# A change to a kernel

A Trainium2 kernel in Tile for eight cores. Each change is traced through the code before it is run; then its result is given, and at the end why.

## The inputs

From the reference program:

~~~python
kernel_name = 'mk_prb_d1_jaxref_r8_1e1753'
~~~

The reference program's inputs, by name, type and shape, before any split over the cores:

~~~text
L0_attn_X: bfloat16 [2, 2048, 128]
L0_attn_Wq: bfloat16 [4, 128, 128]
L0_attn_Wk: bfloat16 [4, 128, 128]
L0_attn_Wv: bfloat16 [4, 128, 128]
L0_attn_Wg: bfloat16 [4, 128, 128]
L0_attn_Wo: bfloat16 [4, 128, 128]
L0_attn_W1: bfloat16 [4, 128, 256]
L0_attn_W2: bfloat16 [4, 256, 128]
L0_attn_ln_scale: bfloat16 [128]
L0_attn_ln_bias: bfloat16 [128]
L0_attn_gn_scale: bfloat16 [4, 128]
L0_attn_gn_bias: bfloat16 [4, 128]
L0_ffn_wg: bfloat16 [128, 8]
L0_ffn_W1: bfloat16 [8, 128, 512]
L0_ffn_b1: bfloat16 [8, 512]
L0_ffn_W2: bfloat16 [8, 512, 128]
L0_ffn_b2: bfloat16 [8, 128]
~~~

## The kernel

This version passes the check below. Parts that the changes do not touch are left out, as marked.

~~~python
import numpy as np
import ml_dtypes
from concourse import mybir
import concourse.bass as bass
F32 = mybir.dt.float32
F16 = mybir.dt.float16
I32 = mybir.dt.int32
BF = mybir.dt.bfloat16
ALU = mybir.AluOpType
ACT = mybir.ActivationFunctionType
AX = mybir.AxisListType
L, D, F, H, DH = 4, 128, 256, 8, 16
E, FE = 8, 512
EPS = 1e-5
CAP = int(4096 / 8 * 1.25) + 1
SLOTS = 128
NB, U = 4, 2
NU = NB // U
MAGIC = float(0x5F3759DF)
def input_shard_spec():
    return {"L0_attn_X": ("core_a", ("core_b", "hbm"), None)}
def _tables():
# ... lines 23 to 71 left out
def kernel(tc, ins, outs):
# ... lines 73 to 80 left out
    I = {k[3:]: v for k, v in ins.items()}
    V, A, P, T, S = nc.vector, nc.scalar, nc.gpsimd, nc.tensor, nc.sync
    grp = [list(range(8))]
    with tc.sbuf_pool(name="const", bufs=1) as cp, tc.sbuf_pool(name="work", bufs=2) as wp, \
            tc.psum_pool(name="px", bufs=1) as px, tc.psum_pool(name="pw", bufs=3) as pw, \
            tc.psum_pool(name="pm", bufs=1) as pmo:
        def bank(dt=F32):
            return pw.tile([128, 512 if dt == F32 else 1024], dt, tag="w", name="w")
        def mbank(dt=F32):
            return pmo.tile([128, 512 if dt == F32 else 1024], dt, tag="m", name="m")
        def mm(o, lhsT, rhs, start, stop=True):
            return T.matmul(o, lhsT=lhsT, rhs=rhs, start=start, stop=stop, skip_group_check=True)
        x = cp.tile([128, NB, D], BF, name="x")
        S.dma_start(out=x[:], in_=I["attn_X"][0].rearrange("(j p) d -> p j d", p=128))
        cb = cp.tile([128, 5, 128], BF, name="cb")
        vecb = cp.tile([128, 2 + 2 * L], BF, name="vecb")
        wqkv = cp.tile([128, L, 384], BF, name="wqkv")
        wg = cp.tile([128, L, D], BF, name="wg")
        wo = cp.tile([128, L, D], BF, name="wo")
        w1 = cp.tile([128, L, F], BF, name="w1")
        w2 = cp.tile([128, L, 2, D], BF, name="w2")
        rot = cp.tile([128, 2, 2, NB, 128], BF, name="rot")
        cf = cp.tile([128, 80], F32, name="cf")
        wgm = cp.tile([128, E], BF, name="wgm")
        sel = cp.tile([8, E, 128], BF, name="sel")
        b1r = cp.tile([E, FE], BF, name="b1r")
        b2r = cp.tile([E, D], BF, name="b2r")
        w1m = cp.tile([128, E, FE], BF, name="w1m")
        w2m = cp.tile([128, E, 4, D], BF, name="w2m")
        pid = S.partition_id()
        def ld(eng, dst, src):
            eng.dma_start(out=dst, in_=src)
        def ld_l(eng, dst, name, ls):
            eng.dma_start(out=dst, in_=I["attn_" + name][ls].rearrange("l d f -> d l f"))
        dw = cp.tile([128, 8, 128], BF, name="dw")
# ... lines 116 to 140 left out
        def late_loads():
            ld(A, sel[:], sel_d[:, :, :])
            ld(A, b1r[:], I["ffn_b1"][:, :])
            ld(A, b2r[:], I["ffn_b2"][:, :])
            for g in range(2):
                es = slice(4 * g, 4 * g + 4)
                ld(A, w1m[:, es], I["ffn_W1"][es].rearrange("e d f -> d e f"))
            for g in range(2):
                es = slice(4 * g, 4 * g + 4)
                ld(A, w2m[:, es], I["ffn_W2"][es].rearrange("e (c p) d -> p e c d", c=4))
        ident, tri, bdm, ones, perm = (cb[:, i] for i in range(5))
        wtab, prior, par, keyc, pcol, e128 = (cf[:, a:b] for a, b in ((0, 8), (8, 16), (16, 18), (18, 26), (26, 34), (34, 42)))
        par32 = cf[:, 48:80]
        class Filler:
            def __init__(self, gen):
                self.gen, self.open, self.done, self.held = gen, set(), set(), None
            def step(self):
                if self.held is not None:
                    if self.held not in self.open:
                        return False
                    self.held = None
                try:
                    m = next(self.gen)
                except StopIteration:
                    self.gen = iter(())
                    self.done.add("end")
                    return False
                if m:
                    k, v = m
                    if k == "gate" and v not in self.open:
                        self.held = v
                    elif k == "done":
                        self.done.add(v)
                return True
            def drain(self, mark):
                while mark not in self.done:
                    assert self.step() or mark in self.done, mark
        def run(gens, pace=1):
            gens = list(gens)
            while gens:
                for g in list(gens):
                    try:
                        next(g)
                    except StopIteration:
                        gens.remove(g)
                for _ in range(pace):
                    fill.step()
        nhalf = cp.tile([128, NB], F32, name="nhalf")
        zz = cp.tile([128, 256], BF, name="zz")
        warm = cp.tile([128, 1], F32, name="warm")
        st = cp.tile([128, NB, 6], F32, name="st0")
        mv = cp.tile([128, NB, 2], F32, name="mv0")
        ve = cp.tile([128, NB], F32, name="ve0")
        r0 = cp.tile([128, NB], F32, name="r0")
        v01 = cp.tile([128, NB], F32, name="v01")
        r01 = cp.tile([128, NB], F32, name="r01")
        xh0 = cp.tile([128, NB, D], BF, name="xh0")
        vec = cp.tile([128, 2 + 2 * L], F32, name="vec")
        lns, lnb = vec[:, 0:1], vec[:, 1:2]
        iota_i = cp.tile([128, E * SLOTS], I32, name="iota_i")
        iota = cp.tile([128, E * SLOTS], F16, name="iota")
        wv = wqkv[:, :, 256:384].rearrange("p l (h v) -> p l h v", h=H)
        vm = cp.tile([128, L, H], F32, name="vm")
        wos = cp.tile([128, L, 2, D], BF, name="wos")
        wsum = cp.tile([128, L, 2], F32, name="wsum")
        wrow = cp.tile([128, L, 4], BF, name="wrow")
        w2s = cp.tile([128, L, 2], F32, name="w2s")
        wot = cp.tile([128, L, 2, D], F32, name="wot")
        xn = cp.tile([128, NB, D], BF, name="xn")
        base = cp.tile([128, NB, D], F32, name="base")
        mean = [cp.tile([128, U], F32, name=f"mean{u}") for u in range(NU)]
        xt = [px.tile([128, U, D], F32, name=f"xres{u}") for u in range(NU)]
        xres = [t[:] for t in xt]
        bb = [px.tile([128, 512], F32, name=f"bb{u}") for u in range(NU)]
        keep = {}
        W = U * 128
        G = U * H
        def prep_v(l):
            V.tensor_reduce(vm[:, l], wv[:, l], axis=AX.X, op=ALU.add)
            yield
            V.tensor_scalar(vm[:, l], vm[:, l], 1.0 / DH, None, ALU.mult)
            yield
            V.tensor_tensor(wv[:, l], wv[:, l], vm[:, l].unsqueeze(2).to_broadcast([128, H, DH]), ALU.subtract)
            yield
        def prep_o(l):
            for k in range(2):
                A.activation(wot[:, l, k], wo[:, l], ACT.Copy, scale=vec[:, 2 + k * L + l:3 + k * L + l], accum_out=wsum[:, l, k:k + 1])
                yield
            if l < L - 1:
                for k in range(2):
                    wj = wp.tile([128, D], BF, name="wj")
                    A.activation(wj[:], w2[:, l, k], ACT.Copy, accum_out=w2s[:, l, k:k + 1])
                    yield
            V.tensor_scalar(wsum[:, l], wsum[:, l], 1.0 / D, None, ALU.mult)
            yield
            V.tensor_tensor(wos[:, l], wot[:, l], wsum[:, l].unsqueeze(2).to_broadcast([128, 2, D]), ALU.subtract)
            yield
            V.tensor_copy(wrow[:, l, 0:2], wsum[:, l])
            yield
            if l < L - 1:
                V.tensor_scalar(w2s[:, l], w2s[:, l], 1.0 / D, None, ALU.mult)
                yield
                V.tensor_tensor(w2[:, l], w2[:, l], w2s[:, l].unsqueeze(2).to_broadcast([128, 2, D]), ALU.subtract)
                yield
                V.tensor_copy(wrow[:, l, 2:4], w2s[:, l])
                yield
        def rms_steps(u, k):
            X = xres[u]
            ss = wp.tile([128, 3], F32, name="ss", bufs=4)
            s6 = wp.tile([128, 6], F32, name="s6", bufs=4)
            sj = wp.tile([128, D], BF, name="sj")
            A.activation(sj[:], X[:, 1], ACT.Square, scale=float(D) ** -0.5, accum_out=ss[:, 2:3])
            V.bn_stats(s6[:], X[:, 0])
            yield
            V.bn_aggr(ss[:, 0:2], s6[:])
            yield
            v1 = wp.tile([128, U], F32, name="v1", bufs=4)
            V.tensor_scalar(v1[:], ss[:, 1:3], EPS, None, ALU.add)
            yield
            rr = wp.tile([128, U], F32, name="rr", bufs=4)
            P.tensor_tensor(rr[:], v1[:], nhalf[:, 0:U], ALU.pow)
            yield
            xh = wp.tile([128, U, D], BF, name="xh", bufs=3)
            V.tensor_tensor(xh[:], X, rr[:].unsqueeze(2).to_broadcast([128, U, D]), ALU.mult)
            k["xh"] = xh
            yield
        def transposed_steps(u, k, xh, tp):
            tb = tp.bitcast(BF)
            for i in range(U):
                T.transpose(tb[:, 128 * i:128 * i + 128], xh[:, i], ident)
            yield
            t = wp.tile([128, W], BF, name="lnT", bufs=4)
            if u == 0:
                A.activation(t[:], tb[:, 0:W], ACT.Identity, bias=lnb, scale=lns)
            else:
                V.tensor_scalar(t[:], tb[:, 0:W], lns, lnb, ALU.mult, ALU.add)
            k["lnT"] = t
            yield
        def rotate(eng, i, u, qkv):
            js = slice(U * u, U * u + U)
            ra = wp.tile([128, U, 128], BF, name=f"ra{i}", bufs=3)
            rb = wp.tile([128, U, 128], BF, name=f"rb{i}", bufs=3)
            src = qkv[:, :, 128 * i:128 * i + 128]
            eng.tensor_tensor(ra[:], src, rot[:, i, 0, js], ALU.mult)
            eng.tensor_tensor(rb[:].rearrange("p j (a s) -> p (j a) s", s=2), src.rearrange("p j (a s) -> p j a s", s=2)[:, :, :, ::-1],
                              rot[:, i, 1, js].rearrange("p j (a s) -> p (j a) s", s=2), ALU.mult)
            return ra, rb
        def a1_first(l, u):
            k = keep[l, u] = {}
            if l == 0:
                xh = xh0[:, U * u:U * u + U]
            else:
                yield from rms_steps(u, k)
                xh = k["xh"]
            k["tq"] = bank()
            yield from transposed_steps(u, k, xh, k["tq"][:, 256:384])
            kv = bb[u][:].rearrange("p (j f) -> p j f", j=U)
            k["kv"], k["ln"] = kv, k["lnT"]
            for i in range(U):
                mm(kv[:, i], k["lnT"][:, 128 * i:128 * i + 128], wqkv[:, l, 128:384], True)
            k["qkv"] = wp.tile([128, U, 384], BF, name="qkv", bufs=4)
            yield
        def a1_rest(l):
            ks = [keep[l, u] for u in range(NU)]
            sp = keep[l, "sp"] = bank()
            for u, k in enumerate(ks):
                for i in range(U):
                    mm(k["tq"][:, 128 * i:128 * i + 128], k["ln"][:, 128 * i:128 * i + 128], wqkv[:, l, 0:128], True)
            for u, k in enumerate(ks):
                A.activation(k["qkv"][:, :, 128:256], k["kv"][:, :, 0:128], ACT.Copy)
                k["rk"] = rotate(V, 1, u, k["qkv"])
            yield
            for u, k in enumerate(ks):
                A.activation(k["qkv"][:, :, 256:384], k["kv"][:, :, 128:256], ACT.Copy)
                for g in range(4):
                    rows = slice(32 * g, 32 * g + 32)
                    for i in range(U):
                        for a in range(2):
                            mm(sp[rows, 384:416], k["rk"][a][:, i, rows], k["qkv"][:, i, 256 + 32 * g:288 + 32 * g],
                               u == 0 and i == 0 and a == 0, u == NU - 1 and i == U - 1 and a == 1)
            se_ = wp.tile([128, 32], BF, name="se_")
            V.tensor_tensor(se_[:], sp[:, 384:416], par32, ALU.mult)
            keep[l, "se"] = se_
            yield
        def a2(l):
            ks = [keep[l, u] for u in range(NU)]
            sp = keep[l, "sp"]
            for u in (1, 0):
                A.activation(ks[u]["qkv"][:, :, 0:128], ks[u]["tq"][:, 0:W].rearrange("p (j f) -> p j f", j=U), ACT.Copy)
            ks[1]["rq"] = rotate(V, 0, 1, ks[1]["qkv"])
            ks[0]["rq"] = rotate(P, 0, 0, ks[0]["qkv"])
            yield
            for u in range(NU):
                k = ks[u]
                k["qT"] = wp.tile([128, W], BF, name="qT", bufs=3)
                k["kT"] = wp.tile([128, 2, W], BF, name="kT", bufs=3)
                for i in range(U):
                    for a in range(2):
                        mm(bb[u][:, W + 128 * i:W + 128 * i + 128], k["rk"][a][:, i], ident, a == 0, a == 1)
                A.activation(k["kT"][:, 0], bb[u][:, W:2 * W], ACT.Copy, scale=par[:, 0:1])
                V.tensor_scalar(k["kT"][:, 1], bb[u][:, W:2 * W], par[:, 1:2], None, ALU.mult)
                yield
            for b in range(NB - 1):
                for i in range(b + 1):
                    kk = ks[i // U]
                    for a in range(2):
                        mm(sp[:, 128 * b:128 * b + 128], kk["rk"][a][:, i % U], kk["qkv"][:, i % U, 256:384], i == 0 and a == 0, i == b and a == 1)
            for u in (1, 0):
                k = ks[u]
                for i in range(U):
                    for a in range(2):
                        mm(bb[u][:, 128 * i:128 * i + 128], k["rq"][a][:, i], ident, a == 0, a == 1)
                A.activation(k["qT"][:], bb[u][:, 0:W], ACT.Copy)
                if u == 1:
                    sm = keep[l, "sm"] = wp.tile([128, NB - 1, 128], BF, name="sm", bufs=2)
                    V.tensor_tensor(sm[:], sp[:, 0:384].rearrange("p (b f) -> p b f", b=NB - 1), bdm.unsqueeze(1).to_broadcast([128, NB - 1, 128]), ALU.mult)
                yield
            for u in range(NU):
                k = ks[u]
                gp = bank()
                mm(gp[:, 0:W], wg[:, l], k["ln"][:], True)
                th = wp.tile([128, W], BF, name="th")
                A.activation(th[:], gp[:, 0:W], ACT.Tanh, scale=0.5)
                k["gT"] = wp.tile([128, W], BF, name="gT", bufs=4)
                V.scalar_tensor_tensor(k["gT"][:], th[:], 1.0, gp[:, 0:W], ALU.add, ALU.mult)
                yield
            todo = []
            def av(u, g, am):
                k = ks[u]
                for i in range(U):
                    for e in range(2):
                        h = 2 * g + e
                        mm(bb[u][:, 128 * i + 16 * h:128 * i + 16 * h + 16], am[:, 2 * i + e], k["qkv"][:, i, 256 + 16 * h:272 + 16 * h], k.setdefault("first", True), False)
                        k["first"] = False
            for g0 in (0, 2):
                for u in (1, 0):
                    for g in (g0, g0 + 1):
                        k = ks[u]
                        at = bank()
                        rows = slice(32 * g, 32 * g + 32)
                        for i in range(U):
                            for e in range(2):
                                c = 256 * i + 128 * e
                                mm(at[:, c:c + 128], k["kT"][rows, e, 128 * i:128 * i + 128], k["qT"][rows, 128 * i:128 * i + 128], True)
                        am = wp.tile([128, 2 * U, 128], BF, name=f"am{g}", bufs=2)
                        if g % 2 == 0:
                            V.tensor_tensor(am[:], at[:].rearrange("p (a n) -> p a n", n=128), tri.unsqueeze(1).to_broadcast([128, 2 * U, 128]), ALU.mult)
                        else:
                            ar = wp.tile([128, 2 * U, 128], BF, name=f"ar{g}", bufs=2)
                            A.activation(ar[:], at[:].rearrange("p (a n) -> p a n", n=128), ACT.Copy)
                            P.affine_select(am[:], ar[:], pattern=[[0, 2 * U], [1, 128]], compare_op=ALU.is_ge, fill=0.0, base=0, channel_multiplier=-1)
                        todo.append((u, g, am))
                        if len(todo) > 3:
                            av(*todo.pop(0))
                        yield
            for t in todo:
                av(*t)
            for u in (1, 0):
                for i in range(U):
                    j = U * u + i
                    if j:
                        mm(bb[u][:, 128 * i:128 * i + 128], ks[u]["qT"][:, 128 * i:128 * i + 128], sm[:, j - 1], False, False)
            yield
        def cross_state(l, ev):
            s0p = bank()
            for r in range(8):
                mm(s0p[:, 0:32], dw[:, r], ev[:, r], r == 0, r == 7)
            s0 = wp.tile([128, 128], BF, name="s0")
            V.tensor_tensor(s0[:].rearrange("p (g f) -> p g f", g=4), s0p[:, 0:32].unsqueeze(1).to_broadcast([128, 4, 32]), bdm.rearrange("p (g f) -> p g f", g=4), ALU.mult)
            keep[l, "s0"] = s0
            yield
        def stage_b(l, u):
            k = keep[l, u]
            y, qT, gT, s0 = bb[u], k["qT"], k["gT"], keep[l, "s0"]
            X = xres[u]
            for i in range(U):
                sl = slice(128 * i, 128 * i + 128)
                mm(y[:, sl], qT[:, sl], s0[:], False)
            yield
            sq = wp.tile([128, W], F32, name="sq")
            A.activation(sq[:], y[:, 0:W], ACT.Square)
            yield
            gv = wp.tile([128, G], F32, name="gv")
            V.tensor_reduce(gv[:], sq[:].rearrange("p (a v) -> p a v", v=DH), axis=AX.X, op=ALU.add)
            yield
            V.tensor_scalar(gv[:], gv[:], 1.0 / DH, EPS, ALU.mult, ALU.add)
            yield
            gy = wp.tile([128, G], F32, name="gy")
            gt = wp.tile([128, G], F32, name="gt")
            V.tensor_scalar(gy[:].bitcast(I32), gv[:].bitcast(I32), -0.5, MAGIC, ALU.mult, ALU.add)
            yield
            for _ in range(2):
                V.tensor_tensor(gt[:], gy[:], gy[:], ALU.mult)
                yield
                V.scalar_tensor_tensor(gt[:], gt[:], -0.5, gv[:], ALU.mult, ALU.mult)
                yield
                V.scalar_tensor_tensor(gy[:], gt[:], 1.5, gy[:], ALU.add, ALU.mult)
                yield
            yn = wp.tile([128, W], BF, name="yn")
            V.tensor_tensor(yn[:].rearrange("p (a v) -> p a v", v=DH), y[:, 0:W].rearrange("p (a v) -> p a v", v=DH), gy[:].unsqueeze(2).to_broadcast([128, G, DH]), ALU.mult)
            yield
            ytp = y[:, 256:384].bitcast(BF)
            for i in range(U):
                T.transpose(ytp[:, 128 * i:128 * i + 128], yn[:, 128 * i:128 * i + 128], ident)
            for i in range(U):
                mm(X[:, i], gT[:, 128 * i:128 * i + 128], wos[:, l, 1], False, False)
            yield
            yg = wp.tile([128, W], BF, name="yg")
            V.tensor_tensor(yg[:], ytp[:, 0:W], gT[:], ALU.mult)
            yield
            for i in range(U):
                mm(X[:, i], yg[:, 128 * i:128 * i + 128], wos[:, l, 0], False)
            yield
            if l == L - 1:
                for i in range(U):
                    sl = slice(128 * i, 128 * i + 128)
                    mm(y[:, i:i + 1], gT[:, sl], wrow[:, l, 1:2], i == 0, False)
                    mm(y[:, i:i + 1], yg[:, sl], wrow[:, l, 0:1], False)
            yield from rms_steps(u, k)
            if l == L - 1:
                V.tensor_tensor(mean[u][:], mean[u][:], y[:, 0:U], ALU.add)
                js = slice(U * u, U * u + U)
                V.tensor_tensor(base[:, js], base[:, js], mean[u][:].unsqueeze(2).to_broadcast([128, U, D]), ALU.add)
            yield from transposed_steps(u, k, k["xh"], y[:, 384:512])
            for c in range(2):
                mm(y[:, W * c:W * c + W], w1[:, l, 128 * c:128 * c + 128], k["lnT"][:], True)
            yield
            hT = wp.tile([128, 2, W], BF, name="hT", bufs=3)
            A.activation(hT[:].rearrange("p c w -> p (c w)"), y[:, 0:2 * W], ACT.Gelu_apprx_tanh)
            yield
            for i in range(U):
                for c in range(2):
                    mm(X[:, i], hT[:, c, 128 * i:128 * i + 128], w2[:, l, c], False, c == 1)
            yield
            if l < L - 1:
                k["mt"] = (gT, yg, hT)
        def means(l):
            for u in range(NU):
                gT, yg, hT = keep[l, u]["mt"]
                mt = mbank()
                for i in range(U):
                    sl = slice(128 * i, 128 * i + 128)
                    mm(mt[:, i:i + 1], gT[:, sl], wrow[:, l, 1:2], i == 0, False)
                    mm(mt[:, i:i + 1], yg[:, sl], wrow[:, l, 0:1], False, False)
                    for c in range(2):
                        mm(mt[:, i:i + 1], hT[:, c, sl], wrow[:, l, 2 + c:3 + c], False, c == 1)
                yield
                if l == 0:
                    V.tensor_copy(mean[u][:], mt[:, 0:U])
                else:
                    V.tensor_tensor(mean[u][:], mean[u][:], mt[:, 0:U], ALU.add)
                yield
        cnt = cp.tile([128, E], F32, name="cnt")
        cnts = cp.tile([128, 8, E], F32, name="cnts")
        gate = cp.tile([128, NB], F32, name="gate")
        oh = cp.tile([128, NB, E], BF, name="oh")
        ok = cp.tile([128, NB], F32, name="ok")
        ovi = cp.tile([128, 1], I32, name="ovi")
        slot = cp.tile([128, NB], F32, name="slot")
        hi = cp.tile([128, NB], BF, name="hi")
        lo = cp.tile([128, NB], BF, name="lo")
        rk = cp.tile([128, NB], F32, name="rk")
        cw = cp.tile([128, NB], F32, name="cw")
        def routing():
# ... lines 505 to 508 left out
            xT = cp.tile([128, 512], BF, name="xT")
# ... lines 510 to 516 left out
            cs = cp.tile([128, E], F32, name="cs")
            V.tensor_copy(cs[:], lg[:, 32:40])
            yield
            lgs = cp.tile([128, NB, E], F32, name="lgs")
# ... lines 521 to 526 left out
            mx = cp.tile([128, NB], F32, name="mx")
# ... lines 528 to 531 left out
            tz = cp.tile([128, NB, E], F32, name="tz")
            A.activation(tz[:], lgs[:], ACT.Tanh, scale=0.5)
            key = cp.tile([128, NB, E], F32, name="key")
# ... lines 535 to 549 left out
            den = cp.tile([128, NB, E], F32, name="den")
# ... lines 551 to 556 left out
            cums = cp.tile([128, NB, E], F32, name="cums")
# ... lines 558 to 563 left out
            sm_ = cp.tile([128, NB], F32, name="sm_")
# ... lines 565 to 572 left out
            se = cp.tile([128, NB, E], F32, name="se")
            V.tensor_tensor(se[:], oh[:], e128.unsqueeze(1).to_broadcast([128, NB, E]), ALU.mult)
            yield
            ovm = cp.tile([128, 1], F32, name="ovm")
            V.tensor_reduce(ovm[:], cnt[:], axis=AX.X, op=ALU.max)
            yield
            sb = cp.tile([128, NB], F32, name="sb")
# ... lines 580 to 593 left out
        def gating():
            se2 = cp.tile([128, NB, E], F32, name="se2")
            off = cp.tile([128, E], F32, name="off")
# ... lines 597 to 608 left out
        pm = cp.tile([128, NB, E * SLOTS], BF, name="pm")
        xg = cp.tile([128, E * SLOTS], BF, name="xg")
        pt = cp.tile([128, E, 512], BF, name="pt")
        ys = cp.tile([128, E, D], BF, name="ys")
        def gather():
# ... lines 614 to 629 left out
            srow = cp.tile([128, 512], F16, name="srow")
# ... lines 631 to 636 left out
        def experts():
            for e in range(E):
# ... lines 639 to 645 left out
                hs = wp.tile([128, 4, 128], BF, name="hsg", bufs=8)
# ... lines 647 to 649 left out
        def combine():
            for q in range(4):
                yp = mbank()
                for e in (2 * q, 2 * q + 1):
                    yq = yp[:, 128 * (e % 2):128 * (e % 2) + 128]
                    mm(yq, sel[:, e], b2r[:], e % 2 == 0, False)
                    for c in range(4):
                        mm(yq, hss[e][:, c], w2m[:, e, c], False, c == 3)
                        if c == 1:
                            yield
                    yield
                A.activation(ys[:, 2 * q:2 * q + 2].rearrange("p e d -> p (e d)"), yp[:, 0:256], ACT.Copy)
                yield
            mo = mbank()
            for j in range(NB):
                for e in range(E):
                    mm(mo[:, 128 * j:128 * j + 128], pt[:, e, 128 * j:128 * j + 128], ys[:, e], j == 0 and e == 0, e == 7)
                    if e == 3:
                        yield
                yield
            for j in range(NB):
                V.scalar_tensor_tensor(base[:, j], mo[:, 128 * j:128 * j + 128], gate[:, j:j + 1], x[:, j], ALU.mult, ALU.add)
                yield
        def residual_init():
            for j in range(NB):
                V.tensor_scalar(xres[j // U][:, j % U], x[:, j], mv[:, j, 0:1], r0[:, j:j + 1], ALU.subtract, ALU.mult)
                A.activation(xn[:, j], xres[j // U][:, j % U], ACT.Copy)
                yield
        def filler():
            yield from residual_init()
            yield from prep_o(0)
            yield ("done", "prep0")
            yield from prep_v(1)
            yield from prep_o(1)
            yield ("done", "prep1")
            yield from routing()
            yield ("gate", "mean0")
            yield from means(0)
            yield ("gate", "cnts")
            yield from gating()
            yield from prep_v(2)
            yield from prep_o(2)
            yield ("done", "prep2")
            yield from gather()
            yield from prep_v(3)
            yield from prep_o(3)
            yield ("gate", "gelu")
            yield from means(1)
            yield from experts()
            yield ("done", "gelu")
            yield from combine()
            yield ("gate", "mean2")
            yield from means(2)
        fill = Filler(filler())
        def overflow():
            ovr = nc.values_load(ovi[0:1, 0:1], min_val=0, max_val=512)
            with tc.If(ovr > SLOTS):
                xnT_p = bank(BF)
                ohT_p = bank(BF)
                ohv = wp.tile([128, NB, E], BF, name="ohv", bufs=1)
                nok = wp.tile([128, NB], F32, name="nok", bufs=1)
                V.tensor_scalar(nok[:], ok[:], -1.0, 1.0, ALU.mult, ALU.add)
                V.tensor_tensor(ohv[:], oh[:], nok[:].unsqueeze(2).to_broadcast([128, NB, E]), ALU.mult)
                for j in range(NB):
                    T.transpose(xnT_p[:, 128 * j:128 * j + 128], xn[:, j], ident)
                    T.transpose(ohT_p[0:8, 128 * j:128 * j + 128], ohv[:, j], ident)
                xnT = wp.tile([128, 512], BF, name="xnT", bufs=1)
                V.tensor_copy(xnT[:], xnT_p[:, 0:512])
                ohT = wp.tile([8, 512], BF, name="ohT", bufs=1)
                V.tensor_copy(ohT[:], ohT_p[0:8, 0:512])
                mo = bank()
                for e in range(E):
                    mk = bank()
                    mm(mk[:], sel[:, e], ohT[:], True)
                    xm = wp.tile([128, 512], BF, name="xm", bufs=1)
                    V.tensor_tensor(xm[:], xnT[:], mk[:], ALU.mult)
                    b1e = wp.tile([8, FE], BF, name="b1e", bufs=1)
                    V.tensor_scalar(b1e[:], b1r[:], sel[:, e, 0:1], None, ALU.mult)
                    for c in range(4):
                        hp = bank()
                        mm(hp[:], b1e[:, 128 * c:128 * c + 128], ohT[:], True, False)
                        mm(hp[:], w1m[:, e, 128 * c:128 * c + 128], xm[:], False)
                        hs = wp.tile([128, 512], BF, name="hs", bufs=2)
                        A.activation(hs[:], hp[:], ACT.Gelu)
                        mm(mo[:], w2m[:, e, c], hs[:], e == 0 and c == 0, False)
                mm(mo[:], b2r[:], ohT[:], False)
                mos = wp.tile([128, 512], BF, name="mos", bufs=1)
                V.tensor_copy(mos[:], mo[:])
                for j in range(NB):
                    T.transpose(xnT_p[:, 128 * j:128 * j + 128], mos[:, 128 * j:128 * j + 128], ident)
                for j in range(NB):
                    V.scalar_tensor_tensor(base[:, j], xnT_p[:, 128 * j:128 * j + 128], gate[:, j:j + 1], base[:, j], ALU.mult, ALU.add)
        def open_exchange(l, n=1):
            ev = cp.tile([128, 8, 32], BF, name=f"ev{l}")
            cm = tc.collective(replica_groups=grp, shared_outs=[ev[:]] + ([cnts[:]] if n == 2 else []), sems=n)
            return cm, cm.__enter__(), ev
        def send(cc, i, dst, src):
            inc = cc.remote_dma_broadcast_einops(dst, src, remote_sem=cc.sems[i], repeat="R p f -> S p R f")
            cc.wait_inc(cc.sems[i], inc, acquire=[dst])
        ET = mybir.EngineType
        with tc.manual_schedule(engines={ET.PE, ET.Activation, ET.DVE, ET.Pool}):
# ... lines 751 to 753 left out
            for u in range(NU):
                mm(xres[u].rearrange("p j d -> p (j d)"), zz[:, 0:128], zz[:], True)
            P.iota(iota_i[:], pattern=[[1, E * SLOTS]], base=0, channel_multiplier=0)
            P.tensor_copy(iota[:], iota_i[:])
            for j in range(NB):
                V.bn_stats(st[:, j], x[:, j])
            for j in range(NB):
                V.bn_aggr(mv[:, j], st[:, j])
            V.tensor_scalar(v01[:], mv[:, :, 1], 1.0 + EPS, EPS * EPS, ALU.mult, ALU.add)
            for u in range(NU):
                js = slice(U * u, U * u + U)
                P.tensor_tensor(r01[:, js], v01[:, js], nhalf[:, js], ALU.pow)
            V.tensor_scalar(ve[:], mv[:, :, 1], EPS, None, ALU.add)
            P.tensor_tensor(r0[:], ve[:], nhalf[:], ALU.pow)
            V.tensor_copy(vec[:, 0:2], vecb[:, 0:2])
            for _ in prep_v(0):
                pass
            for j in range(NB):
                V.tensor_scalar(xh0[:, j], x[:, j], mv[:, j, 0:1], r01[:, j:j + 1], ALU.subtract, ALU.mult)
            cm, cc, ev = open_exchange(0)
            for l in range(L):
                if l:
                    fill.drain(f"prep{min(l, 2)}")
                run([a1_first(l, u) for u in range(NU)], 0 if l == 0 else 1)
                run([a1_rest(l)], 0 if l == 0 else 1)
                if l == 0:
                    V.tensor_scalar(vec[:, 2:], vecb[:, 2:], 0.5, None, ALU.mult)
                send(cc, 0, ev[:], keep[l, "se"][:])
                cm.__exit__(None, None, None)
                run([a2(l)])
                if l == 0:
                    late_loads()
                    fill.drain("prep0")
                if l < L - 1:
                    cm, cc, ev2 = open_exchange(l + 1, 2 if l == 0 else 1)
                run([cross_state(l, ev)], 0)
                if l == L - 1:
                    fill.open.add("mean2")
                    fill.drain("end")
                    overflow()
                if l == 2:
                    fill.drain("gelu")
                run([stage_b(l, u) for u in range(NU)])
                if l == 0:
                    fill.open.add("mean0")
                    fill.drain("cnt")
                    send(cc, 1, cnts[:], cnt[:])
                    fill.open.add("cnts")
                if l == 1:
                    fill.open.add("gelu")
                if l < L - 1:
                    ev = ev2
            allf = cp.tile([128, 8, 512], BF, name="allf")
            fo = cp.tile([128, 512], BF, name="fo")
            ov = out[:, :, :].flatten().rearrange("(r p f) -> p r f", r=8, p=128)
            pbs = []
            for u in range(NU):
                fin = cp.tile([128, U, D], BF, name=f"fin{u}")
                V.tensor_tensor(fin[:], xres[u], base[:, U * u:U * u + U], ALU.add)
                pb = bank()
                for i in range(U):
# ... lines 815 to 829 left out
~~~

## The check

Each version is built for the chip and then run in the instruction-level simulator with its race detector on. The run must end, and the outputs must be finite and agree with the reference within bounds. A version can fail by a data race, a semaphore race, a deadlock, NaN or inf, wrong values, a read of memory that it has not written, or a refusal by the build. The simulator fills memory that was never written with NaN and refuses most reads of bytes that still belong to an earlier tile. Tile gives a tile its slot at its first write; tiles of one tag take their slots in the order in which the code first writes them, while other ready work may be reordered; a deadlock over slots is found when the kernel is built. The race detector takes semaphore waits and drains, with what follows from them, as order. Queue order serves between TensorE's matmuls and transposes, except in the row-tile case below; on another engine it does not order a compute instruction's write after an earlier compute instruction's read, whatever the distance. It also counts as data races, when nothing orders them, two engines on one PSUM bank and 32-partition quadrant, reads included; two matmuls from different row tiles of one tiling mode into one bank and quadrant; and two Pool instructions in which different Q7 cores both read or both write the same 16 partitions, the cores being counted from each operand's start partition. A wait on an engine's compute instruction covers its earlier compute instructions. Most reads of SBUF or PSUM bytes last written under another tensor's name are refused, padding included.

## Change 1, to the kernel above

~~~diff
--- before.py
+++ after.py
@@ -175,15 +175,19 @@
             def drain(self, mark):
                 while mark not in self.done:
                     assert self.step() or mark in self.done, mark
-        def run(gens, pace=1):
+        def run(gens, lead=0):
             gens = list(gens)
+            for _ in range(lead):
+                for _ in range(next(gens[0]) or 0):
+                    fill.step()
             while gens:
+                n = 0
                 for g in list(gens):
                     try:
-                        next(g)
+                        n += next(g) or 0
                     except StopIteration:
                         gens.remove(g)
-                for _ in range(pace):
+                for _ in range(n):
                     fill.step()
         nhalf = cp.tile([128, NB], F32, name="nhalf")
         zz = cp.tile([128, 256], BF, name="zz")
@@ -246,36 +250,39 @@
                 yield
         def rms_steps(u, k):
             X = xres[u]
-            ss = wp.tile([128, 3], F32, name="ss", bufs=4)
-            s6 = wp.tile([128, 6], F32, name="s6", bufs=4)
-            sj = wp.tile([128, D], BF, name="sj")
-            A.activation(sj[:], X[:, 1], ACT.Square, scale=float(D) ** -0.5, accum_out=ss[:, 2:3])
-            V.bn_stats(s6[:], X[:, 0])
-            yield
-            V.bn_aggr(ss[:, 0:2], s6[:])
-            yield
+            rr = wp.tile([128, U], F32, name="rr", bufs=4)
+            ss = wp.tile([128, U, 2], F32, name=f"ss{u}", bufs=2)
+            if u == 0:
+                s6 = wp.tile([128, U, 6], F32, name="s6", bufs=2)
+                for i in range(U):
+                    V.bn_stats(s6[:, i], X[:, i])
+                for i in range(U):
+                    V.bn_aggr(ss[:, i], s6[:, i])
+            else:
+                for i in range(U):
+                    sj = wp.tile([128, D], BF, name="sj")
+                    A.activation(sj[:], X[:, i], ACT.Square, scale=float(D) ** -0.5, accum_out=ss[:, i, 1:2])
+            yield 1
             v1 = wp.tile([128, U], F32, name="v1", bufs=4)
-            V.tensor_scalar(v1[:], ss[:, 1:3], EPS, None, ALU.add)
-            yield
-            rr = wp.tile([128, U], F32, name="rr", bufs=4)
+            V.tensor_scalar(v1[:], ss[:, :, 1], EPS, None, ALU.add)
             P.tensor_tensor(rr[:], v1[:], nhalf[:, 0:U], ALU.pow)
-            yield
+            yield 3
             xh = wp.tile([128, U, D], BF, name="xh", bufs=3)
             V.tensor_tensor(xh[:], X, rr[:].unsqueeze(2).to_broadcast([128, U, D]), ALU.mult)
             k["xh"] = xh
-            yield
+            yield 0
         def transposed_steps(u, k, xh, tp):
             tb = tp.bitcast(BF)
             for i in range(U):
                 T.transpose(tb[:, 128 * i:128 * i + 128], xh[:, i], ident)
-            yield
+            yield 1
             t = wp.tile([128, W], BF, name="lnT", bufs=4)
             if u == 0:
                 A.activation(t[:], tb[:, 0:W], ACT.Identity, bias=lnb, scale=lns)
             else:
                 V.tensor_scalar(t[:], tb[:, 0:W], lns, lnb, ALU.mult, ALU.add)
             k["lnT"] = t
-            yield
+            yield 1
         def rotate(eng, i, u, qkv):
             js = slice(U * u, U * u + U)
             ra = wp.tile([128, U, 128], BF, name=f"ra{i}", bufs=3)
@@ -299,7 +306,7 @@
             for i in range(U):
                 mm(kv[:, i], k["lnT"][:, 128 * i:128 * i + 128], wqkv[:, l, 128:384], True)
             k["qkv"] = wp.tile([128, U, 384], BF, name="qkv", bufs=4)
-            yield
+            yield 1
         def a1_rest(l):
             ks = [keep[l, u] for u in range(NU)]
             sp = keep[l, "sp"] = bank()
@@ -329,7 +336,6 @@
                 A.activation(ks[u]["qkv"][:, :, 0:128], ks[u]["tq"][:, 0:W].rearrange("p (j f) -> p j f", j=U), ACT.Copy)
             ks[1]["rq"] = rotate(V, 0, 1, ks[1]["qkv"])
             ks[0]["rq"] = rotate(P, 0, 0, ks[0]["qkv"])
-            yield
             for u in range(NU):
                 k = ks[u]
                 k["qT"] = wp.tile([128, W], BF, name="qT", bufs=3)
@@ -339,12 +345,7 @@
                         mm(bb[u][:, W + 128 * i:W + 128 * i + 128], k["rk"][a][:, i], ident, a == 0, a == 1)
                 A.activation(k["kT"][:, 0], bb[u][:, W:2 * W], ACT.Copy, scale=par[:, 0:1])
                 V.tensor_scalar(k["kT"][:, 1], bb[u][:, W:2 * W], par[:, 1:2], None, ALU.mult)
-                yield
-            for b in range(NB - 1):
-                for i in range(b + 1):
-                    kk = ks[i // U]
-                    for a in range(2):
-                        mm(sp[:, 128 * b:128 * b + 128], kk["rk"][a][:, i % U], kk["qkv"][:, i % U, 256:384], i == 0 and a == 0, i == b and a == 1)
+            yield 0
             for u in (1, 0):
                 k = ks[u]
                 for i in range(U):
@@ -352,9 +353,49 @@
                         mm(bb[u][:, 128 * i:128 * i + 128], k["rq"][a][:, i], ident, a == 0, a == 1)
                 A.activation(k["qT"][:], bb[u][:, 0:W], ACT.Copy)
                 if u == 1:
+                    for b in range(NB - 1):
+                        for i in range(b + 1):
+                            kk = ks[i // U]
+                            for a in range(2):
+                                mm(sp[:, 128 * b:128 * b + 128], kk["rk"][a][:, i % U], kk["qkv"][:, i % U, 256:384], i == 0 and a == 0, i == b and a == 1)
                     sm = keep[l, "sm"] = wp.tile([128, NB - 1, 128], BF, name="sm", bufs=2)
-                    V.tensor_tensor(sm[:], sp[:, 0:384].rearrange("p (b f) -> p b f", b=NB - 1), bdm.unsqueeze(1).to_broadcast([128, NB - 1, 128]), ALU.mult)
-                yield
+            yield 0
+            ams = {}
+            for u in (1, 0):
+                k = ks[u]
+                for g in range(4):
+                    at = bb[u] if g == 0 else bank()
+                    rows = slice(32 * g, 32 * g + 32)
+                    for i in range(U):
+                        for e in range(2):
+                            c = 256 * i + 128 * e
+                            mm(at[:, c:c + 128], k["kT"][rows, e, 128 * i:128 * i + 128], k["qT"][rows, 128 * i:128 * i + 128], True)
+                    am = ams[u, g] = wp.tile([128, 2 * U, 128], BF, name=f"am{g}", bufs=2)
+                    if (g + u) % 2 == 0:
+                        V.tensor_tensor(am[:], at[:].rearrange("p (a n) -> p a n", n=128), tri.unsqueeze(1).to_broadcast([128, 2 * U, 128]), ALU.mult)
+                    else:
+                        ar = wp.tile([128, 2 * U, 128], BF, name=f"ar{g}", bufs=2)
+                        A.activation(ar[:], at[:].rearrange("p (a n) -> p a n", n=128), ACT.Copy)
+                        P.affine_select(am[:], ar[:], pattern=[[0, 2 * U], [1, 128]], compare_op=ALU.is_ge, fill=0.0, base=0, channel_multiplier=-1)
+                    if u == 1 and g == 0:
+                        V.tensor_tensor(sm[:], sp[:, 0:384].rearrange("p (b f) -> p b f", b=NB - 1), bdm.unsqueeze(1).to_broadcast([128, NB - 1, 128]), ALU.mult)
+                    yield 0
+            def av(u):
+                k = ks[u]
+                first = True
+                for i in range(U):
+                    j = U * u + i
+                    if j:
+                        mm(bb[u][:, 128 * i:128 * i + 128], k["qT"][:, 128 * i:128 * i + 128], sm[:, j - 1], first, False)
+                        first = False
+                for g in range(4):
+                    for i in range(U):
+                        for e in range(2):
+                            h = 2 * g + e
+                            mm(bb[u][:, 128 * i + 16 * h:128 * i + 16 * h + 16], ams[u, g][:, 2 * i + e], k["qkv"][:, i, 256 + 16 * h:272 + 16 * h], first, False)
+                            first = False
+            av(1)
+            yield 0
             for u in range(NU):
                 k = ks[u]
                 gp = bank()
@@ -363,44 +404,8 @@
                 A.activation(th[:], gp[:, 0:W], ACT.Tanh, scale=0.5)
                 k["gT"] = wp.tile([128, W], BF, name="gT", bufs=4)
                 V.scalar_tensor_tensor(k["gT"][:], th[:], 1.0, gp[:, 0:W], ALU.add, ALU.mult)
-                yield
-            todo = []
-            def av(u, g, am):
-                k = ks[u]
-                for i in range(U):
-                    for e in range(2):
-                        h = 2 * g + e
-                        mm(bb[u][:, 128 * i + 16 * h:128 * i + 16 * h + 16], am[:, 2 * i + e], k["qkv"][:, i, 256 + 16 * h:272 + 16 * h], k.setdefault("first", True), False)
-                        k["first"] = False
-            for g0 in (0, 2):
-                for u in (1, 0):
-                    for g in (g0, g0 + 1):
-                        k = ks[u]
-                        at = bank()
-                        rows = slice(32 * g, 32 * g + 32)
-                        for i in range(U):
-                            for e in range(2):
-                                c = 256 * i + 128 * e
-                                mm(at[:, c:c + 128], k["kT"][rows, e, 128 * i:128 * i + 128], k["qT"][rows, 128 * i:128 * i + 128], True)
-                        am = wp.tile([128, 2 * U, 128], BF, name=f"am{g}", bufs=2)
-                        if g % 2 == 0:
-                            V.tensor_tensor(am[:], at[:].rearrange("p (a n) -> p a n", n=128), tri.unsqueeze(1).to_broadcast([128, 2 * U, 128]), ALU.mult)
-                        else:
-                            ar = wp.tile([128, 2 * U, 128], BF, name=f"ar{g}", bufs=2)
-                            A.activation(ar[:], at[:].rearrange("p (a n) -> p a n", n=128), ACT.Copy)
-                            P.affine_select(am[:], ar[:], pattern=[[0, 2 * U], [1, 128]], compare_op=ALU.is_ge, fill=0.0, base=0, channel_multiplier=-1)
-                        todo.append((u, g, am))
-                        if len(todo) > 3:
-                            av(*todo.pop(0))
-                        yield
-            for t in todo:
-                av(*t)
-            for u in (1, 0):
-                for i in range(U):
-                    j = U * u + i
-                    if j:
-                        mm(bb[u][:, 128 * i:128 * i + 128], ks[u]["qT"][:, 128 * i:128 * i + 128], sm[:, j - 1], False, False)
-            yield
+            av(0)
+            yield 0
         def cross_state(l, ev):
             s0p = bank()
             for r in range(8):
@@ -416,41 +421,41 @@
             for i in range(U):
                 sl = slice(128 * i, 128 * i + 128)
                 mm(y[:, sl], qT[:, sl], s0[:], False)
-            yield
+            yield 1
             sq = wp.tile([128, W], F32, name="sq")
             A.activation(sq[:], y[:, 0:W], ACT.Square)
-            yield
+            yield 2
             gv = wp.tile([128, G], F32, name="gv")
             V.tensor_reduce(gv[:], sq[:].rearrange("p (a v) -> p a v", v=DH), axis=AX.X, op=ALU.add)
-            yield
+            yield 1
             V.tensor_scalar(gv[:], gv[:], 1.0 / DH, EPS, ALU.mult, ALU.add)
-            yield
+            yield 0
             gy = wp.tile([128, G], F32, name="gy")
             gt = wp.tile([128, G], F32, name="gt")
             V.tensor_scalar(gy[:].bitcast(I32), gv[:].bitcast(I32), -0.5, MAGIC, ALU.mult, ALU.add)
-            yield
+            yield 0
             for _ in range(2):
                 V.tensor_tensor(gt[:], gy[:], gy[:], ALU.mult)
-                yield
+                yield 0
                 V.scalar_tensor_tensor(gt[:], gt[:], -0.5, gv[:], ALU.mult, ALU.mult)
-                yield
+                yield 2
                 V.scalar_tensor_tensor(gy[:], gt[:], 1.5, gy[:], ALU.add, ALU.mult)
-                yield
+                yield 2
             yn = wp.tile([128, W], BF, name="yn")
             V.tensor_tensor(yn[:].rearrange("p (a v) -> p a v", v=DH), y[:, 0:W].rearrange("p (a v) -> p a v", v=DH), gy[:].unsqueeze(2).to_broadcast([128, G, DH]), ALU.mult)
-            yield
+            yield 2
             ytp = y[:, 256:384].bitcast(BF)
             for i in range(U):
                 T.transpose(ytp[:, 128 * i:128 * i + 128], yn[:, 128 * i:128 * i + 128], ident)
             for i in range(U):
                 mm(X[:, i], gT[:, 128 * i:128 * i + 128], wos[:, l, 1], False, False)
-            yield
+            yield 2
             yg = wp.tile([128, W], BF, name="yg")
             V.tensor_tensor(yg[:], ytp[:, 0:W], gT[:], ALU.mult)
-            yield
+            yield 3
             for i in range(U):
                 mm(X[:, i], yg[:, 128 * i:128 * i + 128], wos[:, l, 0], False)
-            yield
+            yield 2
             if l == L - 1:
                 for i in range(U):
                     sl = slice(128 * i, 128 * i + 128)
@@ -464,14 +469,14 @@
             yield from transposed_steps(u, k, k["xh"], y[:, 384:512])
             for c in range(2):
                 mm(y[:, W * c:W * c + W], w1[:, l, 128 * c:128 * c + 128], k["lnT"][:], True)
-            yield
+            yield 2
             hT = wp.tile([128, 2, W], BF, name="hT", bufs=3)
             A.activation(hT[:].rearrange("p c w -> p (c w)"), y[:, 0:2 * W], ACT.Gelu_apprx_tanh)
-            yield
+            yield 2
             for i in range(U):
                 for c in range(2):
                     mm(X[:, i], hT[:, c, 128 * i:128 * i + 128], w2[:, l, c], False, c == 1)
-            yield
+            yield 2
             if l < L - 1:
                 k["mt"] = (gT, yg, hT)
         def means(l):
@@ -670,13 +675,12 @@
             for j in range(NB):
                 V.scalar_tensor_tensor(base[:, j], mo[:, 128 * j:128 * j + 128], gate[:, j:j + 1], x[:, j], ALU.mult, ALU.add)
                 yield
-        def residual_init():
-            for j in range(NB):
-                V.tensor_scalar(xres[j // U][:, j % U], x[:, j], mv[:, j, 0:1], r0[:, j:j + 1], ALU.subtract, ALU.mult)
-                A.activation(xn[:, j], xres[j // U][:, j % U], ACT.Copy)
+        def token_copies():
+            for u in range(NU):
+                A.activation(xn[:, U * u:U * u + U], xres[u], ACT.Copy)
                 yield
         def filler():
-            yield from residual_init()
+            yield from token_copies()
             yield from prep_o(0)
             yield ("done", "prep0")
             yield from prep_v(1)
@@ -770,27 +774,31 @@
                 pass
             for j in range(NB):
                 V.tensor_scalar(xh0[:, j], x[:, j], mv[:, j, 0:1], r01[:, j:j + 1], ALU.subtract, ALU.mult)
+            for j in range(NB):
+                V.tensor_scalar(xres[j // U][:, j % U], x[:, j], mv[:, j, 0:1], r0[:, j:j + 1], ALU.subtract, ALU.mult)
             cm, cc, ev = open_exchange(0)
             for l in range(L):
                 if l:
                     fill.drain(f"prep{min(l, 2)}")
-                run([a1_first(l, u) for u in range(NU)], 0 if l == 0 else 1)
-                run([a1_rest(l)], 0 if l == 0 else 1)
+                run([a1_first(l, u) for u in range(NU)])
+                run([a1_rest(l)])
                 if l == 0:
                     V.tensor_scalar(vec[:, 2:], vecb[:, 2:], 0.5, None, ALU.mult)
                 send(cc, 0, ev[:], keep[l, "se"][:])
                 cm.__exit__(None, None, None)
+                if l == L - 1:
+                    fill.open.add("mean2")
+                    fill.drain("end")
                 run([a2(l)])
                 if l == 0:
                     late_loads()
                     fill.drain("prep0")
                 if l < L - 1:
                     cm, cc, ev2 = open_exchange(l + 1, 2 if l == 0 else 1)
-                run([cross_state(l, ev)], 0)
-                if l == L - 1:
-                    fill.open.add("mean2")
-                    fill.drain("end")
+                else:
                     overflow()
+                    A.activation(warm[:], nhalf[:, 0:1], ACT.Gelu_apprx_tanh)
+                run([cross_state(l, ev)])
                 if l == 2:
                     fill.drain("gelu")
                 run([stage_b(l, u) for u in range(NU)])
~~~

### Trace

1. Hunks in order.
 - `run` loses `pace` and gains `lead`; it now steps the filler by the sum of the yielded numbers.
 - `rms_steps`: `ss` becomes `[128, U, 2]` under tags `ss0`/`ss1`. For u=0 VectorE does both blocks; for u=1 ScalarE does both.
 - `transposed_steps` and `a1_first`: the yields become 1.
 - `a2`: `sp` matmuls move, `sm` is written later, the g=0 scores go into `bb[u]`, `av` is rewritten per u, and gating moves.
 - `stage_b`: yields become numbers.
 - `residual_init` becomes `token_copies`; the `xres` writes move to the main path.
 - Main loop: the layer-0 pace of 0 is gone from the two a1 runs, `drain("end")` moves before `a2(3)`, `overflow` moves before `cross_state`, and a `warm` activation is added.

2. `run` arithmetic. `n += next(g) or 0` treats a bare yield as 0, so `a1_rest` and `cross_state` (bare yields) step nothing. The `a2` yields are 0. `lead` is never passed, so its loop makes zero trips. A finished generator raises before the addition, so it adds nothing. The helper itself is sound. What remains open is which filler work now runs earlier.

3. Filler position at layer 0. Before the change, both a1 runs had pace 0 when l == 0. Now `run([a1_first(l, u) for u in range(NU)])` steps it. For l=0 each generator skips `rms_steps`, and yields 1 (transposes), 1 (`lnT`), 1 (`kv`).
 - Round 1: n = 2, two steps. `token_copies` issues `xn[:, 0:2]`, then `xn[:, 2:4]`.
 - Round 2: n = 2. Step three resumes `token_copies`, which ends, and enters `prep_o(0)`, which issues `A.activation(wot[:, l, k], wo[:, l], ACT.Copy, scale=vec[:, 2 + k * L + l:3 + k * L + l], ...)` with l=0, k=0, so the scale is `vec[:, 2:3]`. Step four has k=1 and scale `vec[:, 6:7]`.
 - Round 3: n = 2, the two `w2` sums.
 - Round 4: both generators stop, n = 0.

4. Who writes `vec[:, 2:3]` before that? `vec` is a const tile declared after the loads. `V.tensor_copy(vec[:, 0:2], vecb[:, 0:2])` writes columns 0 and 1 only. Columns 2 to 9 are written by `V.tensor_scalar(vec[:, 2:], vecb[:, 2:], 0.5, None, ALU.mult)`, which still stands after `run([a1_rest(l)])` when l == 0. In the old order the filler's first step came in `run([a2(l)])`, after that line. In the new order the activations of step 3 are traced before it. No gate precedes `prep_o(0)` in `filler()`, so `held` cannot stop them.

5. Could something reorder or cover this? The region is a `manual_schedule` for PE, Activation, DVE and Pool. Even with reordering, a read traced before the write is a write-after-read: the later write must follow the read, never the reverse. The left-out lines 116 to 140 stand before `vec` exists. Lines 751 to 753 are three lines at the head of the schedule, where `nhalf`, `zz` and `warm` still need their first writes; no printed line there fills `vec[:, 2:]`, and the diff does not touch them. The const pool has one slot per name and no earlier tile gives up those bytes, so the eight columns are memory never written, filled with NaN. The two scales are read from it. This is a definite failure on every schedule.

6. `rms_steps`. For u=0, `bn_aggr(ss[:, i], ...)` writes mean and variance, and column 1 is read. For u=1, only `ss[:, i, 1:2]` is written by the accumulator, and `ss[:, :, 1]` reads just that. The Pool `pow` has SBUF operands only, as the Trainium skill's PSUM page requires. `sj` takes two slots of its tag in turn. Every byte read here has a writer.

7. Accumulation in `av`. For u=1, the first matmul is i=0, j=2 with start True over columns 0:128; it clears the whole bank's bits. The i=1 matmul finds clear bits and overwrites, then the `am` products add. For u=0, j=0 is skipped, i=1 starts at columns 128:256, and the i=0 products meet clear bits on 0:128 and overwrite, each 16-column group once. The Trainium skill's PSUM page states exactly this rule for a `first_mm` clear. `s0` later adds with start False. The sums come out right.

8. `at = bb[u] if g == 0`. Its four matmuls cover columns 0:512 after `kT` and `qT` have read them; these are RAW/WAR dependencies on the same tile. They all use partitions 0:32, one row tile. The masked copy reads the bank before `av` overwrites it. No open group is left in `bb[u]` to be destroyed.

9. Slots of `w`, three buffers. After `a1_rest`, `tq0`, `tq1` and `sp` hold all three. The first `bank()` in `a2` is for u=1, g=1, after both `tq` reads and after `sm` read `sp`. At l=3 the moved `drain("end")` falls while all three are held; the remaining filler work is at most the end of `combine` and `means(2)`, which take `mbank()` only. So no cycle follows from the printed lines. `experts`, `gather`, `routing` and `gating` are partly left out and are not guessed at.

10. `am{g}` is written for u=1 then u=0, two slots. `sm` is written at u=1, g=0 before `av(1)` reads it. Its `bufs=2` suffices.

11. `xres` on the main path. The zero matmul sets the bits, VectorE then writes the values, and `stage_b` accumulates with start False. `token_copies` is traced before any of that, so `xn` holds the untouched residual.

12. `overflow` moved ahead of `cross_state`. It uses `xnT_p`, `ohT_p`, then `mo` and temporaries, with `ohT_p` released after its copy; `s0p` is not yet taken. `base` is final after `drain("end")`. The `warm` activation reads `nhalf`, already filled. These moves hold.

13. Weighing. The one fault found is certain: step three of the filler at layer 0 reads `vec[:, 2:3]` before its only writer. It comes in the first layer, ahead of any output. If the simulator lets the NaN scale through, `wot`, `wos` and `wsum` become NaN and the failure would show as NaN instead; the direct event is the read of unwritten bytes. The forecast is a failure by a read of never-written memory.

Verdict before the run: it reads memory that it has not written, or goes out of bounds (chance of passing: 4 in 100).

### Result

The version read memory that it had not written, or went out of bounds.

~~~text
concourse.bass_interp.WorkerFailure: Worker process crashed during simulation: 1 (exit code 1), 2 (exit code 1), 3 (exit code 1), 4 (exit code 1), 5 (exit code 1), 6 (exit code 1), 7 (exit code 1), 8 (exit code 1)
Worker 1 raised RuntimeError: Attempt to read data for sbuf tensor vec_163 (id: 33) accessed memory that's uninitialized
(The other workers' errors are in this exception's `raised`, and on stderr.)
~~~

## Trying a fix

Steps 3 to 5 found this fault: the unwritten sbuf tensor `vec_163` in worker 1's line is `vec`, whose columns 2 to 9 lack their writer when `prep_o(0)` starts. The repair must supply all eight halved columns before the first filler step, so their one writer moves ahead of layer 0.

~~~diff
--- before.py
+++ after.py
@@ -777,4 +777,5 @@
             for j in range(NB):
                 V.tensor_scalar(xres[j // U][:, j % U], x[:, j], mv[:, j, 0:1], r0[:, j:j + 1], ALU.subtract, ALU.mult)
+            V.tensor_scalar(vec[:, 2:], vecb[:, 2:], 0.5, None, ALU.mult)
             cm, cc, ev = open_exchange(0)
             for l in range(L):
@@ -783,6 +784,4 @@
                 run([a1_first(l, u) for u in range(NU)])
                 run([a1_rest(l)])
-                if l == 0:
-                    V.tensor_scalar(vec[:, 2:], vecb[:, 2:], 0.5, None, ALU.mult)
                 send(cc, 0, ev[:], keep[l, "se"][:])
                 cm.__exit__(None, None, None)
~~~

Every scale that `prep_o` reads now has its halved value before `run` can step the filler, and the new filler pace stays. The move adds no tile and changes no slot count. The remaining risk is a fault hidden behind the first layer: the left-out filler parts now meet other phases of the main path, and `overflow` and the scores in `bb[u]` have not yet run. The printed order of those looks sound, so a pass is likely. Chance of passing: 84 in 100.

The patched version passed the check.

The pass confirms that the early filler steps run once `vec[:, 2:]` is filled; the patched version was not run on a chip. This cures the fault, adds no wait beyond the one the data needs, and keeps the filler inside layer 0's a1 runs. It gives up only the late place of one VectorE write, which now precedes that work. The words "must supply all eight halved columns before the first filler step" ask for more than the fault needs: in layer 0's a1 runs only `vec[:, 2:3]` and `vec[:, 6:7]` are read, in filler steps three and four, and the other six columns are read later. Directly after `V.tensor_copy(vec[:, 0:2], vecb[:, 0:2])` would serve as well.

## Why change 1 failed

The deciding rule is one of trace order, taken from the code and borne out by the runs: a read is ordered only after the writes traced before it, so a later write cannot supply it. Before the change `0 if l == 0 else 1` kept the filler still until `a2`, past that write. On a chip the activation would scale `wo` by leftover bytes and spoil `wos` and `wsum`, so harm follows from the code (not run).

The trace in hindsight. The forecast was right, and steps 3 and 4 decided it. The counts of two steps in each of three rounds hold.

Step 11 is false where it says "traced before any of that": `token_copies` comes after the zero matmul and the VectorE writes of `xres`, and only before `stage_b`.

Step 12 is false in "`base` is final after `drain("end")`": `stage_b` at l == L - 1 still adds `mean[u]` to `base`.

Step 5's view of the left-out lines 751 to 753, and step 12's "already filled" for `nhalf`, rest on unprinted code. The first result settles step 13's doubt: the read is refused before any NaN spreads. No second fault was named, and the pass of the patched version showed none behind the first.

To carry over. When a change alters how many filler steps run in an early phase, count them by hand and check that every tile column the reached filler work reads is already written, since a pace of 0 may have been the only guard.
